# A change to a kernel

A Trainium2 kernel in Tile for eight cores. Each change is traced through the code before it is run; then its result is given, and at the end why.

## The inputs

From the reference program:

~~~python
kernel_name = 'mk_hybrid_d1_jaxref_r4_710573'
~~~

The reference program's inputs, by name, type and shape, before any split over the cores:

~~~text
L0_attn_a_x: bfloat16 [16, 512, 256]
L0_attn_a_in_proj_w: bfloat16 [256, 1024]
L0_attn_a_in_proj_b: bfloat16 [1024]
L0_attn_a_conv_w: bfloat16 [512, 1, 4]
L0_attn_a_conv_b: bfloat16 [512]
L0_attn_a_x_proj_w: bfloat16 [512, 544]
L0_attn_a_x_proj_b: bfloat16 [544]
L0_attn_a_dt_proj_w: bfloat16 [16, 512]
L0_attn_a_dt_proj_b: bfloat16 [512]
L0_attn_a_D: bfloat16 [512]
L0_attn_a_out_proj_w: bfloat16 [512, 256]
L0_attn_a_out_proj_b: bfloat16 [256]
L0_attn_b_w_q: bfloat16 [256, 256]
L0_attn_b_w_k: bfloat16 [256, 256]
L0_attn_b_w_v: bfloat16 [256, 256]
L0_ffn_Wr: bfloat16 [256, 8]
L0_ffn_W1: bfloat16 [8, 256, 1024]
L0_ffn_b1: bfloat16 [8, 1024]
L0_ffn_W2: bfloat16 [8, 1024, 256]
L0_ffn_b2: bfloat16 [8, 256]
~~~

## The kernel

This version passes the check below.

~~~python
from contextlib import nullcontext
import concourse.bass as bass
from concourse import mybir
from concourse.kernels.custom_comms.operand import get_peer_info
from concourse.libnrt import PhysicalAddress
BF = mybir.dt.bfloat16
F32 = mybir.dt.float32
ALU = mybir.AluOpType
AF = mybir.ActivationFunctionType
AX = mybir.AxisListType
DM, DI, NS, T, NB = 256, 512, 16, 512, 2
E, H, CAP = 8, 1024, 80
EPS = 1e-5
BIG = 30000.0
def input_shard_spec():
    return {"L0_attn_a_x": (("core_a", "core_b", "hbm"), None, None)}
class K:
    turn, tail = 0, False
    tags, sfx = ["mA", "mB"], "A"
    def __init__(self, tc, ins, out):
        self.tc, self.nc, self.ins, self.out = tc, tc.nc, {k: v[:] for k, v in ins.items()}, out[:]
    def mm(self, out, lhsT, rhs, start=True, stop=True):
        self.nc.tensor.matmul(out, lhsT, rhs, start=start, stop=stop, skip_group_check=True)
    def act(self, out, in_, func, **kw):
        self.nc.scalar.activation(out, in_, func, **kw)
    def ptag(self):
        self.turn += 1
        return self.tags[self.turn % len(self.tags)]
    def ps(self):
        return self.psum.tile([128, 512], F32, name="mm", tag=self.ptag())
    def psb(self):
        return self.psum.tile([128, 1024], BF, name="mmb", tag=self.ptag())
    def masked(self, name, cmp, base, fill_in, fill, pat, shape=None, cm=1, dt=BF, src=None):
        nc = self.nc
        t = src
        if src is None:
            t = self.last = self.const.tile(shape or [128, 128], dt, name=name)
            nc.gpsimd.memset(t[:], fill_in)
        nc.gpsimd.affine_select(out=t[:], in_=t[:], pattern=pat, compare_op=cmp, fill=fill, base=base, channel_multiplier=cm)
        return t
    def ft(self, name, shape, off, dt=BF):
        return self.fp.tile(shape, dt, name=name, offset=off)
    def st_(self, name, shape, dt=F32):
        return self.sp.tile(shape, dt, name=name, tag=name + self.sfx, bufs=1)
    def setup(self):
        nc, ins = self.nc, self.ins
        c = self.const
        A = "L0_attn_a_"
        ld = nc.sync.dma_start
        self.x_in = []
        for b in range(NB):
            self.x_in.append(self.big.tile([128, 2, 2, DM], BF, name=f"xin{b}"))
        def load_x(b, eng):
            src = ins[A + "x"][b].rearrange("(h p r) c -> p r h c", h=2, p=128, r=2)
            for r in range(2):
                eng.dma_start(out=self.x_in[b][:, r, :, :], in_=src[:, r, :, :])
        load_x(0, nc.sync)
        warm = self.ft("warm", [128, 512], 13312)
        nc.vector.memset(warm[:], 0.0)
        p = self.ps()
        for i in range(18):
            self.mm(p[:], warm[:, 0:128], warm[:], start=i == 0, stop=i == 17)
        rows = self.ft("rows", [128, 128], 12288)
        nc.gpsimd.memset(rows[:], 0.0)
        self.ident = self.masked("ident", ALU.not_equal, 0, 0.0, 1.0, [[-1, 128]])
        cw = self.ft("cw", [128, 4, 4], 12544)
        nc.scalar.dma_start(out=rows[0:8, :], in_=ins[A + "in_proj_b"].rearrange("(r p) -> r p", p=128))
        nc.scalar.dma_start(out=cw[:], in_=ins[A + "conv_w"].rearrange("(d p) o k -> p d (o k)", p=128))
        nc.scalar.dma_start(out=rows[8:12, :], in_=ins[A + "conv_b"].rearrange("(r p) -> r p", p=128))
        self.w_in = self.ft("w_in", [128, 2, 2 * DI], 0)
        win = ins[A + "in_proj_w"].rearrange("(k p) n -> p k n", p=128)
        ld(out=self.w_in[:, :, 0:512], in_=win[:, :, 0:512])
        ld(out=self.w_in[:, :, 512:1024], in_=win[:, :, 512:1024])
        nc.scalar.dma_start(out=rows[12:16, :], in_=ins[A + "x_proj_b"][32:544].rearrange("(r p) -> r p", p=128))
        nc.scalar.dma_start(out=rows[16:20, :], in_=ins[A + "dt_proj_b"].rearrange("(r p) -> r p", p=128))
        nc.scalar.dma_start(out=rows[20:24, :], in_=ins[A + "D"].rearrange("(r p) -> r p", p=128))
        nc.scalar.dma_start(out=rows[24:25, :], in_=ins[A + "x_proj_b"][0:128].rearrange("(r p) -> r p", p=128))
        load_x(1, nc.sync)
        self.w_xp = c.tile([128, 4, 544], BF, name="w_xp")
        ld(out=self.w_xp[:], in_=ins[A + "x_proj_w"].rearrange("(k p) n -> p k n", p=128))
        self.w_dt = c.tile([128, DI], BF, name="w_dt")
        nc.gpsimd.memset(self.w_dt[:], 0.0)
        ld(out=self.w_dt[0:16, :], in_=ins[A + "dt_proj_w"])
        self.bbp = c.tile([128, NS], BF, name="bbp")
        nc.gpsimd.memset(self.bbp[:], 0.0)
        ld(out=self.bbp[0:1, :], in_=ins[A + "x_proj_b"][16:32].rearrange("(o n) -> o n", o=1))
        self.nhalf = c.tile([128, 4], F32, name="nhalf")
        nc.gpsimd.memset(self.nhalf[:], -0.5)
        self.row0 = self.masked("row0", ALU.not_equal, 0, 0.0, 1.0, [[0, 128]])
        p = self.psb()
        nc.tensor.transpose(p[:, 0:128], rows[:], self.ident[:])
        self.vec = c.tile([128, 32], F32, name="vec")
        nc.vector.tensor_copy(self.vec[:], p[:, 0:32])
        cwf = self.ft("cwf", [128, 4, 4], 12576, F32)
        nc.vector.tensor_copy(cwf[:], cw[:])
        self.cwf = cwf
        self.cdiag = self.ft("cdiag", [128, 4, 4, 128], 4096)
        self.ddiag = c.tile([128, 4, 128], BF, name="ddiag")
        self.w_out = c.tile([128, 4, DM], BF, name="w_out")
        ld(out=self.w_out[:], in_=ins[A + "out_proj_w"].rearrange("(k p) n -> p k n", p=128))
        self.opb = c.tile([128, DM], BF, name="opb")
        nc.gpsimd.memset(self.opb[:], 0.0)
        ld(out=self.opb[0:1, :], in_=ins[A + "out_proj_b"].rearrange("(o n) -> o n", o=1))
    def diags(self):
        nc, cwf = self.nc, self.cwf
        for d in range(4):
            for k in range(4):
                nc.vector.tensor_scalar(self.cdiag[:, d, k, :], self.ident[:], cwf[:, d, k : k + 1], None, ALU.mult)
        for d in range(4):
            nc.gpsimd.tensor_scalar(self.ddiag[:, d, :], self.ident[:], self.vec[:, 20 + d : 21 + d], 0.0, ALU.mult, ALU.add)
    def qk_weights(self):
        nc, ins, c, ld = self.nc, self.ins, self.const, self.nc.sync.dma_start
        self.w_q, self.w_k = [self.ft(f"w_{n}", [128, 2, DM], 8192 + 1024 * i) for i, n in enumerate("qk")]
        self.w_v = c.tile([128, 2, DM], BF, name="w_v")
        for n, t in zip("qkv", (self.w_q, self.w_k, self.w_v)):
            ld(out=t[:], in_=ins[f"L0_attn_b_w_{n}"].rearrange("(k p) n -> p k n", p=128))
        wqT = self.ft("wqT", [128, 2, DM], 10240)
        wkT = self.ft("wkT", [128, 2, DM], 11264)
        for src, dst in ((self.w_q, wqT), (self.w_k, wkT)):
            p = self.psb()
            for dk in range(2):
                for ck in range(2):
                    nc.tensor.transpose(p[:, dk * 256 + ck * 128 : dk * 256 + ck * 128 + 128], src[:, ck, dk * 128 : dk * 128 + 128], self.ident[:])
            self.act(dst[:], p[:, 0:512].rearrange("p (a b) -> p a b", a=2), AF.Copy)
        self.wqk = c.tile([128, 2, DM], BF, name="wqk")
        p = self.ps()
        for ck in range(2):
            for dk in range(2):
                self.mm(p[:, ck * 256 : ck * 256 + 256], wqT[:, dk, ck * 128 : ck * 128 + 128], wkT[:, dk, :], start=(ck == 0 and dk == 0), stop=(dk == 1))
        self.act(self.wqk[:], p[:].rearrange("p (a b) -> p a b", a=2), AF.Copy)
    def load_w2(self):
        self.w2 = []
        for e in range(E):
            t = self.w2p.tile([128, 8, DM], BF, name=f"w2_{e}", offset=e * 4096)
            self.nc.sync.dma_start(out=t[:], in_=self.ins["L0_ffn_W2"][e].rearrange("(k p) n -> p k n", p=128))
            self.w2.append(t)
        p = self.ps()
        for e in range(E):
            for cc in range(2):
                for hc in range(4, 8):
                    self.mm(p[:, cc * 8 + e : cc * 8 + e + 1], self.w2[e][:, hc, cc * 128 : cc * 128 + 128], self.b1h[:, e, hc : hc + 1], start=(e == 0 and cc == 0 and hc == 4), stop=hc == 7)
        self.nc.vector.tensor_tensor(self.b2[:], self.b2[:], p[:, 0:16].rearrange("p (a b) -> p a b", a=2), ALU.add)
    def ln(self, x, pool, pow_=True):
        nc = self.nc
        st = pool.tile([128, 4, 6], F32, name="st", tag="st" + self.sfx)
        mv = pool.tile([128, 4, 2], F32, name="mv", tag="mv" + self.sfx)
        for j in range(4):
            nc.vector.bn_stats(st[:, j, :], x[:, j, :])
            nc.vector.bn_aggr(mv[:, j, :], st[:, j, :])
        rs = pool.tile([128, 4], F32, name="rs", tag="rs" + self.sfx)
        nc.vector.tensor_scalar(rs[:], mv[:, :, 1], EPS, None, ALU.add)
        if pow_:
            nc.gpsimd.tensor_tensor(rs[:], rs[:], self.nhalf[:], ALU.pow)
        else:
            I32 = mybir.dt.int32
            y = pool.tile([128, 4], F32, name="nry", tag="nry" + self.sfx)
            t = pool.tile([128, 4], F32, name="nrt", tag="nrt" + self.sfx)
            nc.vector.tensor_scalar(y[:].bitcast(I32), rs[:].bitcast(I32), 1, None, ALU.logical_shift_right)
            nc.vector.tensor_scalar(y[:].bitcast(I32), y[:].bitcast(I32), -1, 0x5F3759DF, ALU.mult, ALU.add)
            nc.vector.tensor_scalar(rs[:], rs[:], -0.5, None, ALU.mult)
            for _ in range(3):
                nc.vector.tensor_tensor(t[:], y[:], y[:], ALU.mult)
                nc.vector.tensor_tensor(t[:], t[:], rs[:], ALU.mult)
                nc.vector.scalar_tensor_tensor(y[:], t[:], 1.5, y[:], ALU.add, ALU.mult)
            rs = y
        xn = pool.tile([128, 4, DM], BF, name="xn", tag="xn" + self.sfx, bufs=1)
        for j in range(4):
            nc.vector.tensor_scalar(xn[:, j, :], x[:, j, :], mv[:, j, 0:1], rs[:, j : j + 1], ALU.subtract, ALU.mult)
        p = self.psb()
        for cc in range(2):
            for j in range(4):
                nc.tensor.transpose(p[:, cc * 512 + j * 128 : cc * 512 + j * 128 + 128], xn[:, j, cc * 128 : cc * 128 + 128], self.ident[:])
        xnT = pool.tile([128, 2, T], BF, name="xnT", tag="xnT" + self.sfx, bufs=1)
        self.act(xnT[:, 0], p[:, 0:512], AF.Copy)
        nc.vector.tensor_copy(xnT[:, 1], p[:, 512:1024])
        return xn, xnT
    def buf(self, b, name, shape, off):
        if b == 0:
            return self.w2p.tile(shape, BF, name=name + "0", offset=off)
        return self.mp.tile(shape, BF, name=name + "1")
    def mamba_a(self, b):
        nc = self.nc
        m = self.mp
        S = self.st[b]
        x = self.x_in[b][:].rearrange("p r h c -> p (r h) c")
        xn, xnT = self.ln(x, self.sp, pow_=b == 1)
        xz = self.buf(b, "xz", [128, 8, T], 16384)
        xcs = xz[:, 0:4, :].rearrange("p d (r k) -> p d r k", r=2)
        sz = xz[:, 4:8, :]
        S.update(x=x, xcs=xcs, sz=sz)
        yield
        for d in range(4):
            p = self.ps()
            for cc in range(2):
                self.mm(p[:], self.w_in[:, cc, d * 128 : d * 128 + 128], xnT[:, cc, :], start=cc == 0, stop=cc == 1)
            src = p[:].rearrange("p (a b) -> p a b", a=2)
            if b == 1 and d == 2:
                xt = self.ft("xt", [128, 516], 18432)
                nc.vector.memset(xt[:, 0:3], 0.0)
                nc.vector.tensor_scalar(xt[:, 3:515].rearrange("p (k r) -> p r k", r=2), src, self.vec[:, d : d + 1], None, ALU.add)
                acc = self.ft("acc", [128, 512], 14336 + 2048 * (d % 2), F32)
                nc.vector.tensor_scalar(acc[:], xt[:, 0:512], self.cwf[:, d, 0:1], None, ALU.mult)
                for k in range(1, 4):
                    nc.vector.scalar_tensor_tensor(acc[:], xt[:, k : k + 512], self.cwf[:, d, k : k + 1], acc[:], ALU.mult, ALU.add)
                self.act(xcs[:, d, :, :], acc[:].rearrange("p (k r) -> p r k", r=2), AF.Silu, bias=self.vec[:, 8 + d : 9 + d])
                yield
                continue
            xp = self.mp.tile([128, 2, 258], BF, name="xp", tag="xp")
            nc.gpsimd.memset(xp[:, :, 0:2], 0.0)
            nc.vector.tensor_scalar(xp[:, :, 2:258], p[:].rearrange("p (a b) -> p a b", a=2), self.vec[:, d : d + 1], None, ALU.add)
            q = self.ps()
            taps = [[(1, 0), (0, 1), (1, 1), (0, 2)], [(0, 1), (1, 1), (0, 2), (1, 2)]]
            for r in range(2):
                for k, (sr, off) in enumerate(taps[r]):
                    self.mm(q[:, r * 256 : r * 256 + 256], self.cdiag[:, d, k, :], xp[:, sr, off : off + 256], start=(r == 0 and k == 0), stop=k == 3)
            self.act(xcs[:, d, :, :], q[:].rearrange("p (a b) -> p a b", a=2), AF.Silu, bias=self.vec[:, 8 + d : 9 + d])
            yield
        for d in range(4):
            p = self.ps()
            for cc in range(2):
                self.mm(p[:], self.w_in[:, cc, 512 + d * 128 : 512 + d * 128 + 128], xnT[:, cc, :], start=cc == 0, stop=cc == 1)
            self.act(sz[:, d, :], p[:], AF.Silu, bias=self.vec[:, 4 + d : 5 + d])
            yield
    def setup2(self):
        nc, ins = self.nc, self.ins
        c = self.const
        A = "L0_attn_a_"
        ld = nc.sync.dma_start
        self.w_r = c.tile([128, 2, E], BF, name="w_r")
        ld(out=self.w_r[:], in_=ins["L0_ffn_Wr"].rearrange("(k p) n -> p k n", p=128))
        rows = self.ft("rowsB", [128, 128], 12800)
        nc.gpsimd.memset(rows[:], 0.0)
        ld(out=rows[0:64, :], in_=ins["L0_ffn_b1"].rearrange("e (k p) -> (e k) p", p=128))
        for cc in range(2):
            ld(out=rows[64 + 8 * cc : 72 + 8 * cc, :], in_=ins["L0_ffn_b2"][:, cc * 128 : cc * 128 + 128])
        p = self.psb()
        nc.tensor.transpose(p[:, 0:128], rows[:], self.ident[:])
        self.b1 = c.tile([128, E, 8], F32, name="b1")
        nc.vector.tensor_copy(self.b1[:], p[:, 0:64].rearrange("p (a b) -> p a b", a=E))
        self.b1h = c.tile([128, E, 8], BF, name="b1h")
        nc.vector.tensor_copy(self.b1h[:], p[:, 0:64].rearrange("p (a b) -> p a b", a=E))
        self.nb1 = c.tile([128, E, 8], F32, name="nb1")
        nc.vector.tensor_scalar(self.nb1[:], self.b1[:], -1.0, None, ALU.mult)
        self.b2 = c.tile([128, 2, E], F32, name="b2")
        nc.vector.tensor_copy(self.b2[:], p[:, 64:80].rearrange("p (a b) -> p a b", a=2))
        self.w1 = self.big.tile([128, E, 2, H], BF, name="w1")
        for e in range(E):
            ld(out=self.w1[:, e], in_=ins["L0_ffn_W1"][e].rearrange("(k p) n -> p k n", p=128))
        self.lt = self.masked("lt", ALU.is_ge, 0, 0.0, 1.0, [[-1, 128]])
        self.le = self.masked("le", ALU.is_gt, 0, 0.0, 1.0, [[-1, 128]])
        self.ones = c.tile([128, 128], BF, name="ones")
        nc.gpsimd.memset(self.ones[:], 1.0)
        self.negl = self.masked("negl", ALU.is_ge, 0, 0.0, -1e9, [[-1, 128]])
        self.negs = self.masked("negs", ALU.is_gt, 0, 0.0, -1e9, [[-1, 128]])
        m4 = self.sp.tile([128, 4], F32, name="m4", bufs=1)
        nc.vector.tensor_reduce(m4[:], self.ident[:].rearrange("p (m e) -> p e m", e=4), AX.X, ALU.add)
        self.emask = c.tile([128, 5, E], F32, name="emask")
        nc.gpsimd.memset(self.emask[:], 0.0)
        for h, ks, ps in ((0, (0, 1), (0, 128)), (0, (2,), (0, 64)), (1, (2,), (64, 128)), (1, (3, 4), (0, 128))):
            for k in ks:
                nc.vector.tensor_copy(self.emask[ps[0] : ps[1], k, h * 4 : h * 4 + 4], m4[ps[0] : ps[1], :])
        self.iota1 = c.tile([128, CAP, 4], BF, name="iota1")
        nc.gpsimd.iota(self.iota1[:], pattern=[[1, CAP], [0, 4]], base=1, channel_multiplier=0, allow_small_or_imprecise_dtypes=True)
    def diag_b(self, Bt, dB, js):
        for j in js:
            self.nc.gpsimd.affine_select(out=dB[:, j], in_=Bt[:, j, :].unsqueeze(2).to_broadcast([128, NS, 128]), pattern=[[0, NS], [-1, 128]], compare_op=ALU.is_equal, fill=0.0, base=0, channel_multiplier=1)
    def delta(self, b, ds):
        nc = self.nc
        dl = self.buf(b, "dl", [128, 4, 2, 258], 28672)
        nc.gpsimd.memset(dl[:, :, :, 256:258], 0.0)
        for d in range(4):
            p = self.ps()
            self.mm(p[:], self.w_dt[:, d * 128 : d * 128 + 128], ds[:])
            self.act(dl[:, d, :, 0:256], p[:].rearrange("p (a b) -> p a b", a=2), AF.Softplus, bias=self.vec[:, 16 + d : 17 + d])
        return dl
    def mamba_b(self, b):
        nc = self.nc
        m = self.mp
        S = self.st[b]
        xcs = S["xcs"]
        xcf = xcs.rearrange("p d r k -> p d (r k)")
        def proj_b():
            p = self.ps()
            for j in range(4):
                for k in range(4):
                    self.mm(p[:, j * 16 : j * 16 + 16], xcf[:, k, j * 128 : j * 128 + 128], self.w_xp[:, k, 16:32], start=(j == 0 and k == 0), stop=False)
                self.mm(p[:, j * 16 : j * 16 + 16], self.row0[:], self.bbp[:], start=False)
            Bt = m.tile([128, 4, NS], BF, name="Bt", tag="Bt", bufs=2)
            nc.vector.tensor_copy(Bt[:], p[:, 0:64].rearrange("p (a b) -> p a b", a=4))
            return Bt
        def proj_d():
            p = self.ps()
            for k in range(4):
                self.mm(p[:], self.w_xp[:, k, 0:128], xcf[:, k, :], start=k == 0, stop=k == 3)
            ds = self.ft("ds1", [128, T], 16384) if b else m.tile([128, T], BF, name="ds", tag="ds")
            nc.vector.tensor_scalar(ds[:], p[:], self.vec[:, 24:25], None, ALU.add)
            return ds
        ds = proj_d()
        dB = self.buf(b, "dB", [128, 4, NS, 128], 0)
        if b == 0:
            Bt = proj_b()
            self.diag_b(Bt, dB, range(4))
        yield
        dl = self.delta(b, ds)
        yield
        if b:
            Bt = proj_b()
            self.diag_b(Bt, dB, range(4))
            yield
        Bs = m.tile([128, 2], F32, name="Bs", tag="Bs")
        nc.vector.tensor_reduce(Bs[:], Bt[:, 0:2, :], AX.X, ALU.add)
        dS = m.tile([128, 2, 128], BF, name="dS", tag="dS", bufs=2)
        for h in range(2):
            nc.vector.tensor_scalar(dS[:, h, :], self.ident[:], Bs[:, h : h + 1], None, ALU.mult)
        yield
        u = self.buf(b, "u", [128, 4, T], 24576)
        for d in range(4):
            p = self.ps()
            for k in range(4):
                self.mm(p[:], self.w_xp[:, k, 32 + d * 128 : 32 + d * 128 + 128], xcf[:, k, :], start=k == 0, stop=k == 3)
            if b == 0 and d >= 2:
                nc.vector.tensor_scalar(u[:, d, :], p[:], self.vec[:, 12 + d : 13 + d], None, ALU.add)
            else:
                self.act(u[:, d, :], p[:], AF.Identity, bias=self.vec[:, 12 + d : 13 + d])
            if b:
                yield
        yield
        v = xcs
        for d in range(4):
            nc.vector.tensor_tensor(v[:, d], dl[:, d, :, 0:256], u[:, d, :].rearrange("p (a b) -> p a b", a=2), ALU.mult)
        vT = m.tile([128, 2, 2, DI], BF, name="vT", tag="vT", bufs=2)
        dT = m.tile([128, 2, DI], BF, name="dT", tag="dT", bufs=2)
        for r in range(3):
            p = self.psb()
            for h in range(2):
                for d in range(4):
                    src = v[:, d, r, h * 128 : h * 128 + 128] if r < 2 else dl[:, d, 1, h * 128 : h * 128 + 128]
                    nc.tensor.transpose(p[:, h * 512 + d * 128 : h * 512 + d * 128 + 128], src, self.ident[:])
            dst = vT[:, r] if r < 2 else dT[:]
            nc.vector.tensor_copy(dst, p[:].rearrange("p (a b) -> p a b", a=2))
            if b:
                yield
        yield
        S.update(dB=dB, dS=dS, u=u, dl=dl, vT=vT, dT=dT)
    def mamba_c(self, b):
        nc = self.nc
        m = self.mp
        S = self.st[b]
        x, sz, dB, dS, u, dl, vT, dT = (S[k] for k in ("x", "sz", "dB", "dS", "u", "dl", "vT", "dT"))
        yg = S["xcs"].rearrange("p d r k -> p d (r k)")
        for dp in range(2):
            ys = []
            lam = m.tile([128, 2, 256], F32, name="lam", tag="lam", bufs=2)
            nc.vector.tensor_tensor(lam[:], dl[:, dp * 2 : dp * 2 + 2, 0, 0:256], dl[:, dp * 2 : dp * 2 + 2, 1, 0:256], ALU.add)
            nc.vector.memset(lam[:, :, 0:1], BIG)
            a1 = m.tile([128, 2, 256], BF, name="a1", tag="a1")
            self.act(a1[:], lam[:], AF.Exp, scale=-1.0)
            e1 = m.tile([128, 2, 256], BF, name="e1", tag="e1", bufs=2)
            dTp = dT[:, :, dp * 256 : dp * 256 + 256]
            vbc = vT[:, 0, :, dp * 256 : dp * 256 + 256]
            self.act(e1[:], dTp, AF.Exp, scale=-1.0)
            for dd in range(2):
                d = dp * 2 + dd
                y = self.psum.tile([128, 2, 256], F32, name="y", tag="y")
                self.mm(y[:].rearrange("p a b -> p (a b)"), self.ddiag[:, d, :], u[:, d, :], start=True, stop=False)
                for h in range(2):
                    self.mm(y[:, 0, h * 128 : h * 128 + 128], vT[:, 0, h, d * 128 : d * 128 + 128], dS[:, h, :], start=False, stop=False)
                ys.append(y)
            for np_ in range(NS // 2):
                ap = self.mp.tile([128, 2, 2, 256], BF, name="ap", tag="ap", bufs=3)
                ae = self.mp.tile([128, 2, 2, 256], BF, name="ae", tag="ae", bufs=3)
                W = self.mp.tile([128, 2, 2, 256], BF, name="W", tag="W", bufs=3)
                if np_ == 0:
                    ee = e1
                else:
                    ee = self.mp.tile([128, 2, 256], BF, name="ee", tag="ee", bufs=2)
                    self.act(ee[:], dTp, AF.Exp, scale=-float(np_ * 2 + 1))
                eng = nc.vector if b == 0 and dp == 0 and np_ < 2 else nc.gpsimd
                eng.tensor_tensor(W[:, 0], ee[:], vbc, ALU.mult)
                eng.tensor_tensor(W[:, 1], W[:, 0], e1[:], ALU.mult)
                for i in range(2):
                    n = np_ * 2 + i
                    if i == 0 or np_ % 2 == 0:
                        self.act(ap[:, :, i, :], lam[:], AF.Exp, scale=-float(n + 1))
                    else:
                        nc.gpsimd.tensor_tensor(ap[:, :, 1, :], ap[:, :, 0, :], a1[:], ALU.mult)
                    self.act(ae[:, :, i, :], dl[:, dp * 2 : dp * 2 + 2, 0, 1:257], AF.Exp, scale=-float(n + 1))
                hh = self.mp.tile([128, 2, 2, 256], BF, name="hh", tag="hh", bufs=2)
                for dd in range(2):
                    d = dp * 2 + dd
                    c = self.psum.tile([128, 2, 256], F32, name="c", tag="c")
                    for h in range(2):
                        self.mm(c[:, :, h * 128 : h * 128 + 128], vT[:, 1, h, d * 128 : d * 128 + 128], dB[:, 2 + h, np_ * 2 : np_ * 2 + 2, :], start=h == 0, stop=False)
                    for i in range(2):
                        for h in range(2):
                            self.mm(c[:, i, h * 128 : h * 128 + 128], W[:, i, h, dd * 128 : dd * 128 + 128], dB[:, h, np_ * 2 + i, :], start=False, stop=(i == 1 and h == 1))
                    nc.vector.tensor_tensor_scan(hh[:, dd].rearrange("p a b -> p (a b)"), ap[:, dd].rearrange("p a b -> p (a b)"), c[:].rearrange("p a b -> p (a b)"), 0.0, ALU.mult, ALU.add)
                g = self.mp.tile([128, 2, 2, 256], BF, name="g", tag="g", bufs=2)
                nc.vector.tensor_tensor(g[:], ae[:], hh[:], ALU.mult)
                last = np_ == NS // 2 - 1
                for dd in range(2):
                    for i in range(2):
                        self.mm(ys[dd][:, 1, :], self.ident[:], hh[:, dd, i, :], start=False, stop=False)
                        self.mm(ys[dd][:, 0, 1:256], self.ident[:], g[:, dd, i, 0:255], start=False, stop=last and i == 1)
                yield
            for dd in range(2):
                d = dp * 2 + dd
                nc.vector.tensor_tensor(yg[:, d, :], ys[dd][:].rearrange("p a b -> p (a b)"), sz[:, d, :], ALU.mult)
        xr = self.big.tile([128, 4, DM], F32, name=f"xr{b}")
        S["xr"] = xr
        for jp in range(2):
            p = self.psum.tile([128, 512], F32, name="o", tag="c" if b else "mA")
            for jj in range(2):
                j = jp * 2 + jj
                o = p[:, jj * 256 : jj * 256 + 256]
                for d in range(4):
                    self.mm(o, yg[:, d, j * 128 : j * 128 + 128], self.w_out[:, d, :], start=(jj == 0 and d == 0), stop=False)
                self.mm(o, self.row0[:], self.opb[:], start=False)
            nc.vector.tensor_tensor(xr[:, jp * 2 : jp * 2 + 2, :], x[:, jp * 2 : jp * 2 + 2, :], p[:].rearrange("p (a b) -> p a b", a=2), ALU.add)
        yield
    def gates(self, S, pk):
        nc = self.nc
        def late():
            Sf = S[:].rearrange("p j h c e -> p j (h c e)")
            p = self.ps()
            for k in range(5):
                for j in range(4):
                    self.mm(p[:, k * 8 : k * 8 + 8], Sf[:, j, k * 128 : k * 128 + 128], pk[:, j, :], start=(k == 0 and j == 0), stop=j == 3)
            gm = self.st_("gm", [128, 5, E])
            nc.vector.tensor_tensor(gm[:], p[:, 0:40].rearrange("p (a b) -> p a b", a=5), self.emask[:], ALU.mult)
            gt = self.st_("gt", [128, 5])
            nc.vector.tensor_reduce(gt[:], gm[:], AX.X, ALU.add)
            ST = self.ft("ST", [128, 5, T], 7680)
            for k0 in (0, 2, 4):
                nk = min(2, 5 - k0)
                p = self.psb()
                for k in range(nk):
                    for j in range(4):
                        nc.tensor.transpose(p[:, k * 512 + j * 128 : k * 512 + j * 128 + 128], Sf[:, j, (k0 + k) * 128 : (k0 + k) * 128 + 128], self.ident[:])
                self.act(ST[:, k0 : k0 + nk, :], p[:, 0 : nk * 512].rearrange("p (a b) -> p a b", a=nk), AF.Copy)
            return gt, ST
        return late
    def moe(self, xr, out=None):
        nc = self.nc
        xn, xnT = self.ln(xr, self.sp)
        yield
        p = self.ps()
        for j in range(4):
            for cc in range(2):
                self.mm(p[:, j * 8 : j * 8 + 8], xnT[:, cc, j * 128 : j * 128 + 128], self.w_r[:, cc, :], start=(j == 0 and cc == 0), stop=cc == 1)
        lg = self.st_("lg", [128, 4, E], F32)
        nc.vector.tensor_copy(lg[:], p[:, 0:32].rearrange("p (a b) -> p a b", a=4))
        m8 = self.st_("m8", [128, 4, 8], F32)
        for j in range(4):
            nc.vector.max(m8[:, j, :], lg[:, j, :])
        sel = self.st_("sel", [128, 4, E], BF)
        nc.vector.tensor_tensor(sel[:], lg[:], m8[:, :, 1:2].to_broadcast([128, 4, E]), ALU.is_ge)
        ex = self.st_("ex", [128, 4, E], F32)
        nc.vector.tensor_tensor(ex[:], lg[:], m8[:, :, 0:1].to_broadcast([128, 4, E]), ALU.subtract)
        self.act(ex[:], ex[:], AF.Exp)
        sm = self.st_("sm", [128, 4], F32)
        nc.vector.tensor_reduce(sm[:], ex[:], AX.X, ALU.add)
        nc.vector.reciprocal(sm[:], sm[:])
        nc.vector.tensor_tensor(ex[:], ex[:], sm[:].unsqueeze(2).to_broadcast([128, 4, E]), ALU.mult)
        p = self.ps()
        first = True
        for r in range(2):
            for h in range(2):
                j = r * 2 + h
                terms = []
                for r2 in range(2):
                    if h == 1:
                        terms.append((self.ones, r2 * 2))
                    terms.append((self.le if r2 < r else self.lt, r2 * 2 + h))
                for i, (msk, j2) in enumerate(terms):
                    self.mm(p[:, j * 8 : j * 8 + 8], msk[:], sel[:, j2, :], start=first, stop=i == len(terms) - 1)
                    first = False
        pos = p[:, 0:32].rearrange("p (a b) -> p a b", a=4)
        kp = self.st_("kp", [128, 4, E], F32)
        nc.vector.scalar_tensor_tensor(kp[:], pos, float(CAP), sel[:], ALU.is_lt, ALU.mult)
        q1 = self.st_("q1", [128, 4, E], BF)
        nc.vector.scalar_tensor_tensor(q1[:], pos, 1.0, kp[:], ALU.add, ALU.mult)
        pk = self.st_("pk", [128, 4, E], BF)
        nc.vector.tensor_tensor(pk[:], ex[:], kp[:], ALU.mult)
        S = self.ft("S", [128, 4, 2, CAP, 4], 2560)
        bT = self.ft("bT", [128, 2, E, CAP], 0)
        pd = [self.ps() for _ in range(4)]
        for j in range(4):
            nc.vector.tensor_tensor(S[:, j], self.iota1[:].unsqueeze(1).to_broadcast([128, 2, CAP, 4]), q1[:, j].rearrange("p (h e) -> p h e", h=2).unsqueeze(2).to_broadcast([128, 2, CAP, 4]), ALU.is_equal)
            for cc in range(2):
                for eh in range(2):
                    self.mm(pd[eh * 2 + cc][:, 0:320], xn[:, j, cc * 128 : cc * 128 + 128], S[:, j, eh], start=j == 0, stop=j == 3)
        for eh in range(2):
            for cc in range(2):
                src = pd[eh * 2 + cc][:, 0:320].rearrange("p (c e) -> p e c", e=4)
                if cc == 0:
                    self.act(bT[:, cc, eh * 4 : eh * 4 + 4, :], src, AF.Copy)
                else:
                    nc.vector.tensor_copy(bT[:, cc, eh * 4 : eh * 4 + 4, :], src)
        yield
        late = self.gates(S, pk)
        ys = self.ft("ys", [128, 5, DM], 2560)
        yT = self.ft("yT", [128, 2, 2, CAP, 4], 5120)
        yTf = yT[:].rearrange("p a h c e -> p a (h c e)")
        for es, ks in (((0, 1), ()), ((2, 3), (0, 1)), ((4, 5), ()), ((6, 7), (2, 3, 4))):
            py = self.ps()
            pyv = py[:, 0 : len(es) * 160].rearrange("p (e a c) -> p e a c", a=2, c=CAP)
            for ei, e in enumerate(es):
                hs = self.ft("hs", [128, 8, CAP], 12800 + 1280 * (e % 5))
                for hf in range(2):
                    p = self.ps()
                    for hq in range(4):
                        hc = hf * 4 + hq
                        for cc in range(2):
                            self.mm(p[:, hq * 80 : hq * 80 + 80], self.w1[:, e, cc, hc * 128 : hc * 128 + 128], bT[:, cc, e, :], start=(hq == 0 and cc == 0), stop=cc == 1)
                    if hf == 0:
                        for hq in range(4):
                            self.act(hs[:, hq, :], p[:, hq * 80 : hq * 80 + 80], AF.Relu, bias=self.b1[:, e, hq : hq + 1])
                    else:
                        nc.vector.tensor_tensor(hs[:, 4:8, :], p[:, 0:320].rearrange("p (a b) -> p a b", a=4), self.nb1[:, e, 4:8].unsqueeze(2).to_broadcast([128, 4, CAP]), ALU.max)
                for cc in range(2):
                    for hc in range(8):
                        self.mm(pyv[:, ei, cc, :], self.w2[e][:, hc, cc * 128 : cc * 128 + 128], hs[:, hc, :], start=(ei == 0 and cc == 0 and hc == 0), stop=hc == 7)
                yield
                if e == 1:
                    gt, ST = late()
                    yield
            ne = len(es)
            nc.vector.tensor_tensor(yT[:, :, es[0] // 4, :, es[0] % 4 : es[0] % 4 + ne].rearrange("p a c e -> p e a c"), pyv, self.b2[:, :, es[0] : es[0] + ne].rearrange("p a e -> p e a").unsqueeze(3).to_broadcast([128, ne, 2, CAP]), ALU.add)
            for k in ks:
                p = self.psb()
                for cc in range(2):
                    nc.tensor.transpose(p[:, cc * 128 : cc * 128 + 128], yTf[:, cc, k * 128 : k * 128 + 128], self.ident[:])
                self.act(ys[:, k, :], p[:, 0:256], AF.Copy, scale=gt[:, k : k + 1])
            yield
        for jp in range(2):
            p = self.ps()
            for jj in range(2):
                j = jp * 2 + jj
                for k in range(5):
                    self.mm(p[:, jj * 256 : jj * 256 + 256], ST[:, k, j * 128 : j * 128 + 128], ys[:, k, :], start=(jj == 0 and k == 0), stop=k == 4)
            dst = xr[:, jp * 2 : jp * 2 + 2, :] if out is None else out[jp][:]
            nc.vector.tensor_tensor(dst, xr[:, jp * 2 : jp * 2 + 2, :], p[:].rearrange("p (a b) -> p a b", a=2), ALU.add)
        yield
    def attn(self, xr):
        nc = self.nc
        xn, xnT = self.ln(xr, self.sp)
        yield
        qT = self.ft("qT", [128, 2, T], 0)
        for ck in range(2):
            p = self.ps()
            for cc in range(2):
                self.mm(p[:], self.wqk[:, cc, ck * 128 : ck * 128 + 128], xnT[:, cc, :], start=cc == 0, stop=cc == 1)
            self.act(qT[:, ck, :], p[:], AF.Copy)
        vv = self.ft("vv", [128, 4, DM], 2560)
        for jp in range(2):
            p = self.ps()
            for jj in range(2):
                j = jp * 2 + jj
                for cc in range(2):
                    self.mm(p[:, jj * 256 : jj * 256 + 256], xnT[:, cc, j * 128 : j * 128 + 128], self.w_v[:, cc, :], start=(jj == 0 and cc == 0), stop=cc == 1)
            self.act(vv[:, jp * 2 : jp * 2 + 2, :], p[:].rearrange("p (a b) -> p a b", a=2), AF.Copy)
        yield
        kv = xnT[:].rearrange("p a (r h k) -> p a r h k", r=2, h=2)
        for r in range(2):
            for h in range(2):
                j = r * 2 + h
                nh = h + 1
                p = self.ps()
                pv = p[:].rearrange("p (r h k) -> p r h k", r=2, h=2)
                for cc in range(2):
                    self.mm(pv[:, :, 0:nh, :], qT[:, cc, j * 128 : j * 128 + 128], kv[:, cc, :, 0:nh, :], start=cc == 0, stop=False)
                for r2 in range(2):
                    self.mm(pv[:, r2, h, :], self.ident[:], (self.negl if r2 <= r else self.negs)[:], start=False, stop=r2 == 1)
                mx = self.sp.tile([128, 1], F32, name="mx", tag="mx" + self.sfx)
                nc.vector.tensor_reduce(mx[:], pv[:, :, 0:nh, :], AX.XYZ, ALU.max)
                nc.vector.tensor_scalar(mx[:], mx[:], -1.0 / 16.0, None, ALU.mult)
                pe = self.ft("pe", [128, 2, 2, 128], 15872 + 1024 * (j % 2))
                sm = self.sp.tile([128, 1], F32, name="asm", tag="asm" + self.sfx)
                self.act(pe[:, :, 0:nh, :], pv[:, :, 0:nh, :], AF.Exp, scale=1.0 / 16.0, bias=mx[:], accum_out=sm[:])
                nc.vector.reciprocal(sm[:], sm[:])
                o = self.ps()
                pt = o[:, 256:512].bitcast(BF)
                blocks = [(r2, h2) for r2 in range(2) for h2 in range(nh)]
                for i, (r2, h2) in enumerate(blocks):
                    nc.tensor.transpose(pt[:, i * 128 : i * 128 + 128], pe[:, r2, h2, :], self.ident[:])
                pT = self.ft("pT", [128, 4, 128], 17920 + 1024 * (j % 2))
                n = len(blocks)
                nc.vector.tensor_copy(pT[:, 0:n, :], pt[:, 0 : n * 128].rearrange("p (a b) -> p a b", a=n))
                for i, (r2, h2) in enumerate(blocks):
                    self.mm(o[:, 0:DM], pT[:, i, :], vv[:, r2 * 2 + h2, :], start=i == 0, stop=i == n - 1)
                nc.vector.scalar_tensor_tensor(xr[:, j, :], o[:, 0:DM], sm[:], xr[:, j, :], ALU.mult, ALU.add)
                yield
    def gather(self, b, fin):
        nc = self.nc
        every = [self.gp.tile([128, 8, 2 * DM], BF, name=f"every{b}{r}") for r in range(2)]
        dst = self.out.rearrange("(R b) (h p r) c -> b r h p R c", b=NB, h=2, p=128, r=2)
        with self.tc.collective(replica_groups=[list(range(8))], shared_outs=[ev[:] for ev in every], sems=2) as cc:
            inc = [cc.remote_dma_broadcast_einops(ev[:], fin[r][:].rearrange("p a b -> p (a b)"), remote_sem=cc.sems[r], repeat="R p f -> S p R f") for r, ev in enumerate(every)]
            for r, ev in enumerate(every):
                cc.wait_inc(cc.sems[r], inc[r], acquire=[ev[:]])
        for r in range(2):
            src = every[r][:].rearrange("p R (h c) -> h p R c", h=2)
            for h in range(2):
                (nc.sync if h else nc.scalar).dma_start(out=dst[b, r, h], in_=src[h])
    def collect(self, b, fin, every):
        nc, tc = self.nc, self.tc
        dst = self.out.rearrange("(R b) (h p r) c -> b r h p R c", b=NB, h=2, p=128, r=2)
        with tc.collective(replica_groups=[list(range(8))], shared_outs=[ev[:] for ev in every], sems=2) as cc:
            for arm in tc.SwitchCoreId([mybir.EngineType.Pool], n=128):
                rank = arm.logical % 8
                root = next(pa for pa in (PhysicalAddress.from_phys(int(arm) // 8 * 8 + k, node_id=arm.node_id_4) for k in range(8)) if pa.to_logical() == arm.logical - rank)
                if rank:
                    to = get_peer_info(arm.pa, root)
                    for r in range(2):
                        cc.remote_dma(every[r][:, rank - 1, :], fin[r][:].rearrange("p a b -> p (a b)"), remote_sem=cc.sems[r], pid=to.peer_pid, routing_id=to.peer_routing_id, dma_engine_mask=to.peer_dma_mask)
                else:
                    cc.wait_entry_barrier(synchronizes=[])
                    for r in range(2):
                        n = 0
                        for k in range(8):
                            pa = PhysicalAddress.from_phys(int(arm) // 8 * 8 + k, node_id=arm.node_id_4)
                            if pa.to_logical() != arm.logical:
                                n += get_peer_info(pa, arm.pa).peer_dma_mask.bit_count()
                        cc.wait_inc(cc.sems[r], n, acquire=[every[r][:]])
        for r in range(2):
            src = every[r][:].rearrange("p R (h c) -> h p R c", h=2)
            for h in range(2):
                eng = nc.sync if h else nc.scalar
                eng.dma_start(out=dst[b, r, h][:, 0, :], in_=fin[r][:, h, :])
                eng.dma_start(out=dst[b, r, h][:, 1:8, :], in_=src[h])
    def rest(self, b):
        xr = self.st[b]["xr"]
        yield from self.moe(xr)
        yield from self.attn(xr)
        fin = [self.sp.tile([128, 2, DM], BF, name=f"fin{b}{r}", bufs=1) for r in range(2)]
        yield from self.moe(xr, out=fin)
        self.st[b]["fin"] = fin
    def step(self, strm, n=1):
        gen, self.tags, self.sfx, pool = strm
        if pool is not None:
            self.fp = pool
        for _ in range(n):
            try:
                next(gen)
            except StopIteration:
                return False
        return True
    def drain(self, strm):
        while self.step(strm):
            pass
    def run(self):
        tc = self.tc
        self.st = [{}, {}]
        ALLT, LO, HI = ["mA", "mB", "c", "y"], ["mA", "mB"], ["c", "y"]
        with (
            tc.sbuf_pool(name="const", bufs=1) as self.const,
            tc.sbuf_pool(name="big", bufs=1) as self.big,
            tc.sbuf_pool(name="sp", bufs=2) as self.sp,
            tc.sbuf_pool(name="w2p", bufs=1) as self.w2p,
            tc.sbuf_pool(name="fp", bufs=1) as fp,
            tc.psum_pool(name="psum", bufs=2) as self.psum,
        ):
            self.fp = fp
            with tc.sbuf_pool(name="mp", bufs=1) as self.mp:
                self.tags, self.sfx = ALLT, "A"
                self.setup()
                a0 = (self.mamba_a(0), ALLT, "A", fp)
                self.step(a0)
                self.diags()
                self.drain(a0)
                self.drain((self.mamba_a(1), ALLT, "B", fp))
                b0 = (self.mamba_b(0), ALLT, "A", fp)
                b1 = (self.mamba_b(1), ALLT, "B", fp)
                self.step(b0)
                self.step(b1)
                self.step(b0)
                self.step(b1)
                self.step(b1)
                self.drain(b0)
                b1 = (b1[0], LO, "B", fp)
                c0 = (self.mamba_c(0), HI, "A", fp)
                self.step(c0, 3)
                while self.step(b1):
                    self.step(c0)
                self.tags = LO
                self.setup2()
                self.drain(c0)
                self.tags = LO
                self.load_w2()
                c1 = (self.mamba_c(1), HI, "A", fp)
                r0 = (self.rest(0), LO, "B", fp)
                self.step(c1)
                self.step(r0)
                self.qk_weights()
                while self.step(c1):
                    self.step(r0)
            with tc.sbuf_pool(name="fp2", bufs=1, reuse_waits="tile") as fp2, tc.sbuf_pool(name="gp", bufs=1, reuse_waits="tile") as self.gp:
                self.tail = True
                r1 = (self.rest(1), HI, "A", fp2)
                self.step(r0, 4)
                self.step(r1, 27)
                self.drain(r0)
                self.gather(0, self.st[0]["fin"])
                self.drain((r1[0], ALLT, "A", fp2))
                every = [self.gp.tile([128, 7, 2 * DM], BF, name=f"got{r}") for r in range(2)]
                for ev in every:
                    self.nc.gpsimd.memset(ev[:], 0.0)
                self.collect(1, self.st[1]["fin"], every)
def kernel(tc, ins, outs):
    K(tc, ins, outs[0]).run()
~~~

## The check

Each version is built for the chip and then run in the instruction-level simulator with its race detector on. The run must end, and the outputs must be finite and agree with the reference within bounds. A version can fail by a data race, a semaphore race, a deadlock, NaN or inf, wrong values, a read of memory that it has not written, or a refusal by the build. The simulator fills memory that was never written with NaN and refuses most reads of bytes that still belong to an earlier tile. Tile gives a tile its slot at its first write; tiles of one tag take their slots in the order in which the code first writes them, while other ready work may be reordered; a deadlock over slots is found when the kernel is built.

## Change 1, to the kernel above

~~~diff
--- before.py
+++ after.py
@@ -12,6 +12,7 @@
 E, H, CAP = 8, 1024, 80
 EPS = 1e-5
 BIG = 30000.0
+BANKS = {"mA": 2, "mB": 1, "c": 3, "y": 2}
 def input_shard_spec():
     return {"L0_attn_a_x": (("core_a", "core_b", "hbm"), None, None)}
 class K:
@@ -27,9 +28,11 @@
         self.turn += 1
         return self.tags[self.turn % len(self.tags)]
     def ps(self):
-        return self.psum.tile([128, 512], F32, name="mm", tag=self.ptag())
+        t = self.ptag()
+        return self.psum.tile([128, 512], F32, name="mm", tag=t, bufs=BANKS[t])
     def psb(self):
-        return self.psum.tile([128, 1024], BF, name="mmb", tag=self.ptag())
+        t = self.ptag()
+        return self.psum.tile([128, 1024], BF, name="mmb", tag=t, bufs=BANKS[t])
     def masked(self, name, cmp, base, fill_in, fill, pat, shape=None, cm=1, dt=BF, src=None):
         nc = self.nc
         t = src
@@ -361,7 +364,7 @@
             self.act(e1[:], dTp, AF.Exp, scale=-1.0)
             for dd in range(2):
                 d = dp * 2 + dd
-                y = self.psum.tile([128, 2, 256], F32, name="y", tag="y")
+                y = self.psum.tile([128, 2, 256], F32, name="y", tag="y", bufs=BANKS["y"])
                 self.mm(y[:].rearrange("p a b -> p (a b)"), self.ddiag[:, d, :], u[:, d, :], start=True, stop=False)
                 for h in range(2):
                     self.mm(y[:, 0, h * 128 : h * 128 + 128], vT[:, 0, h, d * 128 : d * 128 + 128], dS[:, h, :], start=False, stop=False)
@@ -388,7 +391,7 @@
                 hh = self.mp.tile([128, 2, 2, 256], BF, name="hh", tag="hh", bufs=2)
                 for dd in range(2):
                     d = dp * 2 + dd
-                    c = self.psum.tile([128, 2, 256], F32, name="c", tag="c")
+                    c = self.psum.tile([128, 2, 256], F32, name="c", tag="c", bufs=BANKS["c"])
                     for h in range(2):
                         self.mm(c[:, :, h * 128 : h * 128 + 128], vT[:, 1, h, d * 128 : d * 128 + 128], dB[:, 2 + h, np_ * 2 : np_ * 2 + 2, :], start=h == 0, stop=False)
                     for i in range(2):
@@ -409,7 +412,7 @@
         xr = self.big.tile([128, 4, DM], F32, name=f"xr{b}")
         S["xr"] = xr
         for jp in range(2):
-            p = self.psum.tile([128, 512], F32, name="o", tag="c" if b else "mA")
+            p = self.psum.tile([128, 512], F32, name="o", tag="c" if b else "mA", bufs=BANKS["c" if b else "mA"])
             for jj in range(2):
                 j = jp * 2 + jj
                 o = p[:, jj * 256 : jj * 256 + 256]
@@ -652,7 +655,7 @@
     def run(self):
         tc = self.tc
         self.st = [{}, {}]
-        ALLT, LO, HI = ["mA", "mB", "c", "y"], ["mA", "mB"], ["c", "y"]
+        ALLT, LO, HI = ["mA", "c", "y", "mB", "c", "mA", "y", "c"], ["mA", "mA", "mB"], ["c", "y", "c", "y", "c"]
         with (
             tc.sbuf_pool(name="const", bufs=1) as self.const,
             tc.sbuf_pool(name="big", bufs=1) as self.big,
~~~

### Trace

1. The hunks in order.
 - Hunk 1 adds `BANKS`, with mA 2, mB 1, c 3, y 2.
 - Hunk 2 makes `ps` and `psb` draw the tag first and pass `bufs=BANKS[t]`. `ptag` still counts one turn per call.
 - Hunks 3 to 5 give tiles `y`, `c` and `o` the matching `bufs`.
 - Hunk 6 changes the tag lists. ALLT becomes eight entries, LO becomes mA, mA, mB, and HI becomes c, y, c, y, c.

2. Space. Each tile is 2 KiB per partition (512 fp32, 1024 bf16), which is one bank. The sum 2 + 1 + 3 + 2 is 8 banks. The Trainium skill's PSUM page gives 8 banks of 2 KiB per partition, so the pool fits exactly, as 4 × 2 did.

3. `mamba_c`. Does `ys` overrun tag y? It holds two `y` tiles for a whole `dp`, and y has 2 slots. Beside it `b1`, `setup2` and `load_w2` run with LO, as do the first steps of `r0` beside `c1`, so none of them draws y or c. Tile `c` is read by the scan and freed, and 3 slots only deepen it. Tile `o` takes mA for b=0 and c for b=1; both tags have free slots in turn. Nothing is stuck here.

4. ALLT phase. In `mamba_a`, `p` is evacuated to `xp` before `q` is filled, so neither holds the other up. `mamba_b` evacuates each tile before anything depends on a later one. One slot of mB only serialises this work.

5. `pd = [self.ps() for _ in range(4)]` under LO. Four accumulators are open across j = 0..3, while mA + mB now offer 3 slots. Is that a cycle? First writes go in the order pd0, pd2, pd1, pd3. The remaining matmuls of pd0 need only `xn` and `S[:, j]`, and its evacuation to `bT` needs nothing from pd3. If ready matmuls of pd0 may pass the blocked first write of pd3, pd0 frees its slot and pd3 follows. The printed lines do not force a cycle here, though a strictly in-order TensorE stream would stop.

6. The expert groups of `moe`. `py = self.ps()` is drawn first, then four `p` tiles (two experts, two halves). `py` is first written by the W2 matmuls of the first expert and is read only by the add into `yT`, after the second expert's matmuls `self.mm(pyv[:, ei, cc, :], ..., hs[:, hc, :], ...)`. Those need `hs`, which is evacuated from that expert's `p` tiles. With LO of period 3, the third `p` has the same list position as `py`. If `py` sits at mA, the second mA slot serves the `p` tiles. If it sits at mB, which has one slot, the third `p` needs the bank `py` holds. The question is which turn each `py` gets.

7. Turns up to `rest`.
 - `setup` uses 2.
 - `mamba_a(0)` uses 1 + 8 + 4 = 13, reaching 15.
 - `mamba_a(1)` uses 1 + 7 + 4 = 12, since d == 2 draws only one, reaching 27.
 - Each `mamba_b` uses proj 2, delta 4, u 4, transposes 3 = 13, reaching 53.
 - `setup2` makes 54 and `load_w2` makes 55.
 - The first step of `r0` (`ln`) makes 56, and `qk_weights` draws 3, reaching 59. `mamba_c` draws none.

8. First `moe` of `r0`. Logits 60, pos 61, pd 62 to 65. Group 1 has `py` at 66, `p` at 67–70, and `late` at 71–74. Group 2 has `py` at 75, `p` at 76–79, and two transposes to 81. Group 3 has `py` at 82, `p` to 86. Group 4 has `py` at 87, `p` to 91, and three transposes to 94. The final pair is 95 and 96. Modulo 3 the `py` turns give 0, 0, 1, 0, all mA. This pass through the loop has no cycle.

9. How far `r0` gets before `fp2`. `mamba_c(1)` yields 16 + 1 = 17 times; one step is taken before the loop, so `while self.step(c1)` steps `r0` 16 times, 17 in all. `moe` yields 1 + 1 + 4 + 3 + 3 + 3 + 1 = 16, so step 17 ends after the `ln` of `attn`, at turn 97. `self.step(r0, 4)` covers q and v (98–101) and j blocks 0, 1, 2 (102–107).

10. `self.step(r1, 27)`. One `moe` is 16 yields and 1 + 2 + 4 + 9 + 7 + 5 + 8 + 2 = 38 turns. `attn` is 6 yields and 1 + 2 + 2 + 8 = 13 turns. Five more yields reach the one after `late()` in the second `moe`, for 1 + 2 + 4 + 5 + 4 = 16 turns. The sum is 67, so the counter stands at 174. Under HI, c has three slots and y two, so a held `py` always leaves another slot of its tag; four consecutive draws need at most three c or two y. This stretch is free of cycles.

11. `self.drain(r0)` with LO. The last attention block takes 175 and 176, `ln` 177, logits 178, pos 179, pd 180–183. Group 1 has `py` at 184 (mod 3 = 1, mA), `p` 185–188, `late` 189–192. Group 2 has `py` at 193 (mod 3 = 1, mA), `p` 194–197, transposes 198 and 199. Group 3, `es = (4, 5)`, has `py` at 200, and 200 mod 3 = 2, so mB. Its `p` tiles are 201 (mA), 202 (mA), 203 (mB), 204 (mA).

12. Following group 3. Tiles 201 and 202 make `hs` for e = 4. The W2 matmuls then first write `py`, which takes the only mB bank. Tile 203, the first half of e = 5, is first written later under the same tag, so it must have that bank after `py` is released. `py` is released after the add that reads `pyv` for both experts. That add needs the e = 5 W2 matmuls, they need `hs[:, 0:4]` of e = 5, and that is the Relu out of tile 203. The ring closes through data dependences and the slot, so no reordering of other ready work breaks it. First writes within a tag keep code order, so 203 cannot go ahead of `py`.

13. Remaining places. `attn` pairs `p` and `o`, but `p` is consumed by the `Exp` into `pe` before `o` is filled, so one slot suffices. After `r0`, `r1` runs under ALLT; its next `py` would be at 215, mod 8 = 7, tag c, which has three slots. Matmul operands and accumulation flags are unchanged, and each tile still has a bank of its own, so no bank conflict appears.

14. Weighing. The certain fault is the mB cycle in group 3 of the second `moe` of `r0`; the four `pd` tiles on three slots are a possible earlier stop of the same kind. Both are slot deadlocks, found at the build before any value is computed. The forecast is a deadlock.

Verdict before the run: it deadlocks (chance of passing: 4 in 100).

### Result

The version deadlocked.

~~~text
concourse.bass_interp.DeadlockException: Deadlock detected!
Tile mm_4126 (needed by I-4127, InstMatmult from kernel.py::24) is waiting for a slot of tag 'mB' of pool 'psum' (bufs=1); all of that tag's slots are held by mm_4084.
If the tiles on a line above must be live at the same time, raise bufs= for their tag or give some of them another tag.
Core 0, ins I-4128, InstMatmult from kernel.py::24 deadlocked waiting for instruction I-4127, InstMatmult from kernel.py::24 to start in instruction I-4128
Core 0, ins I-4129, InstMatmult from kernel.py::24 deadlocked waiting for instruction I-4128, InstMatmult from kernel.py::24 to start in instruction I-4129
Core 0, ins I-4133, InstMatmult from kernel.py::24 deadlocked waiting for instruction I-4128, InstMatmult from concourse/kernels/
~~~

## Trying a fix

Step 12 found this ring. The holder mm_4084 is `py` of group (4, 5), turn 200; mm_4126, needed by I-4127, is tile 203. The ids fit: 42 apart is exactly the tiles and instructions between the two draws. `py` needs a tag with two slots.

~~~diff
--- before.py
+++ after.py
@@ -507,5 +507,7 @@
         yTf = yT[:].rearrange("p a h c e -> p a (h c e)")
         for es, ks in (((0, 1), ()), ((2, 3), (0, 1)), ((4, 5), ()), ((6, 7), (2, 3, 4))):
-            py = self.ps()
+            t = self.ptag()
+            t = t if BANKS[t] > 1 else self.tags[0]
+            py = self.psum.tile([128, 512], F32, name="mm", tag=t, bufs=BANKS[t])
             pyv = py[:, 0 : len(es) * 160].rearrange("p (e a c) -> p e a c", a=2, c=CAP)
             for ei, e in enumerate(es):
~~~

Turn 200 now yields mA, so `py` holds one of two mA slots while 201, 202 and 204 pass through the other and 203 has mB alone. The turn count and all other draws stay, and the total stays 8 banks. At turn 227 `py` also moves from mB to mA, beside only one mA tile among its four `p`. The `pd` quartets lie before the reported tile and evidently passed, so a second hidden deadlock looks unlikely. Chance of passing: 90 in 100.

The patched version passed the check.

The run confirms that moving `py` off one-slot tags closes the deadlock and that no second one lay behind it; it does not test turns 200 and 227 apart, and was not on a chip. The patch cures the fault. `BANKS` and the lists stay; `py` gives up its place in the rotation there. "while 201, 202 and 204 pass through the other": 201 and 202 are written before `py` takes its slot.

## Why change 1 failed

The rule that decides is the given Tile rule: a tile takes its slot at its first write, and tiles of one tag are first written in code order. A `py` held for two experts therefore needs a second slot wherever a `p` of its second expert, first written after `py`, shares its tag. Before the change, the pool's `bufs=2` gave every tag that second slot, whatever the turn.

On a chip. The build stops while the instructions are being ordered, so no program exists and nothing reaches a chip.

The trace in hindsight. Step 12 decided it, on the turn count of steps 7 to 11, which holds on recounting.

Step 5's open doubt, four `pd` tiles on three slots, is not the stop reported. The patched version still has three slots for them under LO and passes, so the later first write did wait without closing a ring.

To carry over. When PSUM slots are moved between tags and a rotating tag list changes length, count the turns to each accumulator held across later tiles, and check that no tile first written after it, on which its release depends, draws a tag whose slots are all held until that release.
